# A change to a kernel

A Trainium2 kernel in raw Bass. Each change is traced through the code before it is run; then its result is given, and at the end why.

## The inputs

From the reference program:

~~~python
kernel_name = 'mk_conv_attn_hybrid_d2_conv_nhwc768_r4_42ea50'
~~~

The reference program's inputs, by name, type and shape:

~~~text
x: float32 [8, 16, 16, 192]
L0_conv_n1_w: float32 [192]
L0_conv_n1_b: float32 [192]
L0_conv_qkv_w: float32 [192, 576]
L0_conv_qkv_b: float32 [576]
L0_conv_proj_w: float32 [192, 192]
L0_conv_proj_b: float32 [192]
L0_conv_rel_pos_h: float32 [27, 16]
L0_conv_rel_pos_w: float32 [27, 16]
L0_conv_n2_w: float32 [192]
L0_conv_n2_b: float32 [192]
L0_conv_lin1_w: float32 [192, 768]
L0_conv_lin1_b: float32 [768]
L0_conv_lin2_w: float32 [768, 192]
L0_conv_lin2_b: float32 [192]
L1_attn_W_qkv: float32 [192, 576]
L1_attn_b_qkv: float32 [576]
L1_attn_W_out: float32 [192, 192]
L1_attn_b_out: float32 [192]
L1_ffn_phi: float32 [4, 256, 192]
L1_ffn_w1: float32 [4, 192, 768]
L1_ffn_b1: float32 [4, 768]
L1_ffn_w2: float32 [4, 768, 192]
L1_ffn_b2: float32 [4, 192]
~~~

## The kernel

This version passes the check below. Parts that the changes do not touch are left out, as marked.

~~~python
from contextlib import ExitStack
import concourse.bass as bass
from concourse import mybir
P = 128
F32 = mybir.dt.float32
F32R = mybir.dt.float32r
BF16 = mybir.dt.bfloat16
ALU = mybir.AluOpType
ACT = mybir.ActivationFunctionType
AX = mybir.AxisListType
B, H, W, D = 8, 16, 16, 192
T = H * W
TT = T // P
PAIRS = B // 2
NT = 2 * TT
N = NT * P
R1 = D - P
MLP = 4 * D
MC = MLP // P
WS, NH, HD = 14, 12, 16
G, HG = 3, 4
HP = NH // 2
HALF = WS // 2
QT = HALF * WS
QR = HALF * W
EW = W - WS
EREAL = 2 * H * EW
EPAD = WS * WS - EW * EW
EKEYS = EREAL + EPAD
UH = 2
MAIN = 2 * NH // UH
UNITS = MAIN + NH // UH
REL_BANKS = (2, 4, 5, 1), (7, 3, 6, 0)
AH, AD = 3, 64
NE, NS = 4, 256
ST = NE * NS // P
CQ, CK, CV = 0, G * P, 2 * G * P
CL1 = CV + D
CA = CL1 + MLP
CAV = CA + 3 * P
CPHI = CA + 3 * D
CW1 = CPHI + NE * NS
WALL = CW1 + NE * MLP
CHUNK = 256
N1, N2, L1B, E1B = 6, 14, 18, 24
NCHUNK = WALL // CHUNK
QKV_CHUNKS = -(-CL1 // CHUNK)
A_CHUNKS = CW1 // CHUNK
VB = 7 * HD
EPS = 1e-5
NEG = -1.0e30
def build(nc, x, xe, wall0, wall1, rel, wp, w2a, w2e, bias_cols, bias_rows, b2r, c_ident, c_keys,
          c_border, c_mask, out):
    with ExitStack() as ctx:
        def sb(name, shape, dt=F32):
            return ctx.enter_context(nc.sbuf_tensor(name, shape, dt))
        def sem(name):
            return ctx.enter_context(nc.semaphore(name))
        xres = sb("xres", [P, B * TT, D])
        ws = sb("ws", [P, 4, CW1], F32R)
        with nc.sbuf_tensor("room", [P, 4 * (WALL - CW1)], F32) as room:
# ... lines 62 to 65 left out
        wproj = sb("wproj", [P, 2, 2, D])
        bcol = sb("bcol", [P, 48])
        brow = sb("brow", [P, 2, D])
        stage = sb("stage", [P, 2, CHUNK])
# ... lines 70 to 77 left out
        AREA = 16640
        area = sb("area", [P, AREA])
        ps = ctx.enter_context(nc.psum_tensor("ps", [P, 8, 512], F32))
        def views(spec):
            got, at = [], 0
            for shape in spec:
                size = 1
                for n in shape:
                    size *= n
                v = area[:, at:at + size]
                if len(shape) == 2:
                    v = v.rearrange("p (a b) -> p a b", b=shape[1])
                elif len(shape) == 3:
                    v = v.rearrange("p (a b c) -> p a b c", b=shape[1], c=shape[2])
                elif len(shape) == 4:
                    v = v.rearrange("p (a b c d) -> p a b c d", b=shape[1], c=shape[2], d=shape[3])
                got.append(v)
                at += size
            assert at <= AREA, at
            return got
        (qs, qb, ka, kae, relt, pp, pt, xedge) = views([
            (2 * HP, T), (2 * HP, EREAL), (HP, 2, T), (HP, 2, EKEYS), (2 * W, 32), (2, 2 * UH, EKEYS), (2, 2, 512), (D,)])
        ve = room[:, 0:NT * HP * VB].rearrange("p (t a c) -> p t a c", a=HP, c=VB)
        vee = room[:, NT * HP * VB:(NT + 3) * HP * VB].rearrange("p (t a c) -> p t a c", a=HP, c=VB)
        den = room[:, (NT + 3) * HP * VB:(NT + 3) * HP * VB + 2 * N].rearrange("p (u n) -> p u n", u=2)
        kc, kec = pt[:, 0, 1, 0:T], pt[:, 1, 0, 0:EKEYS]
        qraw = pp.rearrange("p a b c -> p (a b c)")[:, 0:G * N].rearrange("p (g n) -> p g n", g=G)
        (hT, w2l) = views([(MC, N), (MC, D)])
        (cqk, cq2, cv, cp, cpt, co) = views([(2, N), (2, N), (NT, AH, AD + 1), (2, 3 * P), (2, 3 * P), (NT, D)])
# ... lines 107 to 114 left out
        maskb = sb("maskb", [P, P], BF16)
        ot0, ot1 = area[:, AREA - 2 * N:AREA - N], area[:, AREA - N:AREA]
        ld_x, ld_w, ld_c, ld_l2, ld_w2 = sem("ld_x"), sem("ld_w"), sem("ld_c"), sem("ld_l2"), sem("ld_w2")
        ld_p, ld_e = sem("ld_p"), sem("ld_e")
        setup_dve, setup_pool = sem("setup_dve"), sem("setup_pool")
        dve_own, pool_own = sem("dve_own"), sem("pool_own")
        w_split = sem("w_split")
        ln_mv, ln_rstd, ln_xn = sem("ln_mv"), sem("ln_rstd"), sem("ln_xn")
        ln_tr, ln_tr_e, ln_xt, ln_xt_e, ln_split = sem("ln_tr"), sem("ln_tr_e"), sem("ln_xt"), sem("ln_xt_e"), sem("ln_split")
        a_q, a_k, a_v, a_qraw, a_ka, a_ve, a_kae = (sem(n) for n in ("a_q", "a_k", "a_v", "a_qraw", "a_ka", "a_ve", "a_kae"))
        a_rel, a_qa, a_qw, a_kb, a_qb = (sem(n) for n in ("a_rel", "a_qa", "a_qw", "a_kb", "a_qb"))
        a_s, a_nm, a_p, a_t, a_ptd, a_pta, a_o, a_on = (sem(n) for n in ("a_s", "a_nm", "a_p", "a_t", "a_ptd", "a_pta", "a_o", "a_on"))
        o_tr, o_td, o_ta, o_proj, o_res = (sem(n) for n in ("o_tr", "o_td", "o_ta", "o_proj", "o_res"))
# ... lines 128 to 133 left out
        mm = nc.tensor.matmul
        def product(out_, wcols, xcols, weights_moving=False):
            x0, x1, x2 = xcols
            c0, c1 = wcols
            w_ = ws[:, :, c0:c1] if c0 < CW1 else wx[:, :, c0 - CW1:c1 - CW1]
            pairs = [(w_[:, 0], x0), (w_[:, 1], x0), (w_[:, 0], x1), (w_[:, 2], x2), (w_[0:R1, 3], x2[0:R1])]
            for n, (wp_, xp_) in enumerate(pairs):
                l, r = (xp_, wp_) if weights_moving else (wp_, xp_)
                last = mm(out_, l, r, start=n == 0, stop=n == len(pairs) - 1)
            return last
        def xcols(a, b):
            return [xs[:, k, a:b] for k in range(3)]
        def scols(a, b):
            return [s[:, a:b] for s in slots]
        def loop(eng, body):
            with eng.Fori(0, PAIRS - 1) as it:
                body(it, True)
            body(PAIRS - 1, False)
        a_xw, a_own, c_own, ln_hi = sem("a_xw"), sem("a_own"), sem("c_own"), sem("ln_hi")
        def unit(u):
            if u < MAIN:
                return QR, 2, 2 * QT, u // HP, u % HP
            return P, 1, EKEYS, None, u - MAIN
        def operands(a):
            return a % 2 * G + a // 2
        from_one = dict(pe=(a_v, a_s, b_y, d_st, d_o, d_y, o_proj), dve=(o_res, b_res, a_ptd, a_on, d_res, d_ye, d_ss), act=(b_gelu, d_cte, d_gelu, a_pta))
        def start_counts(eng, name):
            for s_ in from_one[name]:
                eng.sem_inc(s_, 1)
        def slot_cols(t, b, h):
            return t.rearrange("p (e b s) -> p e b s", e=NE, b=2)[:, 2 * h:2 * h + 2, b, :]
        gate = [sem(f"gate_{n}") for n in ("pe", "dve", "pool")]
        def gated(eng, n):
            eng.sem_inc(gate[n], 1)
        def position_terms(copy, b, q):
            got = ps[:, REL_BANKS[b][q], 0:384].rearrange("p (k a x) -> p a k x", k=4, a=2 * G)
            for s in range(2):
                to = qs[:, b * 2 * G:(b + 1) * 2 * G].rearrange("p a (y x) -> p a y x", x=W)
                rows, cols = slice(64 * s, 64 * s + 32), slice(64 * s + 32, 64 * s + 64)
                copy(to[rows, :, 4 * q:4 * q + 4, :], got[rows])
                last = copy(to[cols].rearrange("p a y x -> p a x y")[:, :, 4 * q:4 * q + 4, :], got[cols])
            return last
        block = ctx.enter_context(nc.Block())
        @block.sync
        def _(sp):
            sp.dma_start(xres[:, 0:NT, :], x[0:N].rearrange("(t p) d -> p t d", p=P)).then_inc(ld_x, 16)
            sp.dma_start(xedge, xe[0]).then_inc(ld_x, 16)
            for dst, src in ((ident[:], c_ident), (bcol[:], bias_cols), (brow[:], bias_rows), (kc, c_keys),
                             (kec, c_border), (pt[:, 0, 0, 0:P], c_mask)):
                sp.dma_start(dst, src).then_inc(ld_c, 16)
            sp.dma_start(xres[:, NT:, :], x[N:].rearrange("(t p) d -> p t d", p=P)).then_inc(ld_x, 16)
            for dst, src in ((relt.rearrange("p a b -> p (a b)"), rel.rearrange("p a b -> p (a b)")), (wproj[:], wp)):
                sp.dma_start(dst, src).then_inc(ld_p, 16)
            for n in range(1, PAIRS):
                sp.wait_ge(ln_xn, n)
                sp.dma_start(xedge, xe[n]).then_inc(ld_e, 16)
            sp.wait_ge(o_res, 1 + 2 * PAIRS)
            sp.dma_start(w2l, w2a).then_inc(ld_l2, 16)
            sp.wait_ge(o_res, 1 + 4 * PAIRS)
            sp.dma_start(w2x, w2e).then_inc(ld_w2, 16)
            sp.dma_start(b2row, b2r).then_inc(ld_w2, 16)
            for it in range(PAIRS):
                sp.wait_ge(d_res, 1 + NT * (it + 1))
                sp.dma_start(out[it * N:(it + 1) * N].rearrange("(t p) d -> p t d", p=P),
                             xres[:, it * NT:(it + 1) * NT, :]).then_inc(stored, 16)
            sp.wait_ge(stored, 16 * PAIRS)
        @block.gpsimd
        def _(pool):
            own = [0]
            def step(ins):
                own[0] += 1
                ins.then_inc(pool_own, 1)
            nc.gpsimd.memset(mhalf[:], -0.5).then_inc(setup_pool, 1)
            pool.wait_ge(setup_pool, 1)
            nc.gpsimd.memset(ot1[R1:P, :], 1.0).then_inc(setup_pool, 1)
            pool.wait_ge(setup_pool, 2)
            def norm_scale(f, tiles, k):
                pool.wait_ge(ln_mv, f + 1)
                gated(pool, 2)
                nc.gpsimd.tensor_scalar(rstd[:, 0:tiles], mv[:, 0:tiles, 1], EPS, 1.0, ALU.add, ALU.mult).then_inc(pool_own, 1)
                pool.wait_ge(pool_own, k)
                nc.gpsimd.tensor_tensor(rstd[:, 0:tiles], rstd[:, 0:tiles], mhalf[:, 0:tiles], ALU.pow).then_inc(ln_rstd, 1)
            def split_chunk(c, k):
                pool.wait_ge(ld_w, c * 32 + 32)
                gated(pool, 2)
                to, cols = ws, bass.ds(c * CHUNK, CHUNK)
                if isinstance(c, int) and c >= A_CHUNKS:
                    to, cols = wx, bass.ds(c * CHUNK - CW1, CHUNK)
                nc.gpsimd.tensor_copy(to[:, 0, cols], stage[:, 0, :]).then_inc(pool_own, 1)
                nc.gpsimd.tensor_copy(to[:, 2, cols], stage[:, 1, :]).then_inc(pool_own, 1)
                pool.wait_ge(pool_own, k + 2)
                nc.gpsimd.tensor_tensor(to[:, 1, cols], stage[:, 0, :], to[:, 0, cols].bitcast(F32), ALU.subtract).then_inc(pool_own, 1)
                nc.gpsimd.tensor_tensor(to[0:R1, 3, cols], stage[0:R1, 1, :], to[0:R1, 2, cols].bitcast(F32), ALU.subtract).then_inc(pool_own, 1)
                pool.wait_ge(pool_own, k + 4)
                pool.sem_inc(w_split, 1)
                if isinstance(c, int) and c == NCHUNK - 1:
                    return
                cols2 = bass.ds((c + 1) * CHUNK, CHUNK)
                pool.dma_start(stage[:, 0, :], wall0[:, cols2]).then_inc(ld_w, 16)
                pool.dma_start(stage[:, 1, :], wall1[:, cols2]).then_inc(ld_w, 16)
            pool.dma_start(stage[:, 0, :], wall0[:, 0:CHUNK]).then_inc(ld_w, 16)
            pool.dma_start(stage[:, 1, :], wall1[:, 0:CHUNK]).then_inc(ld_w, 16)
            k = 0
            for c in range(QKV_CHUNKS):
                split_chunk(c, k)
                k += 4
                if c == 0:
                    norm_scale(0, NT + 1, k + 1)
                    k += 1
            k0 = k
            rest = A_CHUNKS - QKV_CHUNKS
            per = rest // (PAIRS - 1)
            assert per * (PAIRS - 1) == rest
            def body(it, nxt, chunks):
                n = 4 * per + 1
                base = it * n + k0
                pool.wait_ge(ln_split, it + 1)
                pool.wait_ge(a_v, 1 + it * 3)
                gated(pool, 2)
                for k in range(3):
# ... lines 254 to 280 left out
            for ph in range(1, 4):
                for n in range(PAIRS):
# ... lines 283 to 285 left out
                    if ph == 1 and n == 0:
                        pool.wait_ge(o_res, 1 + 2 * PAIRS)
                    while chunk < upto:
                        split_chunk(chunk, k1)
# ... lines 290 to 292 left out
        def _(dve):
            V = nc.vector
            start_counts(dve, "dve")
            def tiles_of(n, tiles):
                return [xres[:, n * NT + j, :] for j in range(NT)] + ([xedge] if tiles > NT else [])
            def front_norm(f, n, tiles, used=()):
                xt_ = tiles_of(n, tiles)
                if tiles > NT:
                    dve.wait_ge(ld_e, 16 * n)
                for j in range(tiles):
                    last = V.bn_stats(st6[:, j, :], xt_[j])
                last.then_inc(dve_own, 1)
                dve.wait_ge(dve_own, f + 1)
                gated(dve, 1)
                for j in range(tiles):
                    last = V.bn_aggr(mv[:, j, :], st6[:, j, :])
                last.then_inc(ln_mv, 1)
                dve.wait_ge(ln_rstd, f + 1)
                dve.wait_ge(ln_tr, 2 * f)
                for s_, v_ in used:
                    dve.wait_ge(s_, v_)
                for j in range(tiles):
                    V.tensor_scalar(xn[:, j, 0:D], xt_[j], mv[:, j, 0:1], rstd[:, j:j + 1], ALU.subtract, ALU.mult)
                    last = V.tensor_scalar(xn[:, j, D:256], xt_[j][:, P:D], mv[:, j, 0:1], rstd[:, j:j + 1],
                                           ALU.subtract, ALU.mult)
                last.then_inc(ln_xn, 1)
            def front_split(f, tiles, *used):
                c = tiles * P
                dve.wait_ge(ln_xt, 2 * f + 2)
                if tiles > NT:
                    dve.wait_ge(ln_xt_e, f + 1)
                for s_, v_ in used:
                    dve.wait_ge(s_, v_)
                V.tensor_copy(xs[:, 0, 0:c], xt[:, 0, 0:c])
                V.tensor_copy(xs[:, 2, 0:c], xt[:, 1, 0:c]).then_inc(ln_hi, 1)
                dve.wait_ge(ln_hi, f + 1)
                V.tensor_tensor(xs[:, 1, 0:c], xt[:, 0, 0:c], xs[:, 0, 0:c].bitcast(F32), ALU.subtract)
                V.tensor_tensor(xs[R1:P, 2, 0:c], xt[R1:P, 1, 0:c], xs[R1:P, 2, 0:c].bitcast(F32), ALU.subtract)\
                    .then_inc(ln_split, 1)
            def residual(it, banks, ready, n0, done):
                for b in range(2):
                    dve.wait_ge(ready, 2 * n0 + b + 2)
                    rows = xres[:, bass.ds(it * NT + 2 * b, 2), :]
                    V.tensor_tensor(rows, ps[:, banks[b], 0:2 * D].rearrange("p (t d) -> p t d", d=D), rows,
                                    ALU.add).then_inc(done, 1)
            V.memset(room[:, 0:(NT + 3) * HP * VB], 0.0).then_inc(setup_dve, 1)
            dve.wait_ge(ld_c, 16 * 6)
            dve.wait_ge(setup_dve, 1)
            for v_ in (ve, vee):
                V.memset(v_.rearrange("p t a (b c) -> p (t a) b c", c=HD)[:, :, 2:7:4, :], 1.0)
            def heads(v_):
                return v_.rearrange("p a (b c) -> p a b c", c=HD)[:, :, 0:5:4, :]
            for s in range(3):
                rows = slice(EREAL, P) if s < 2 else slice(0, P)
                V.tensor_copy(heads(vee[rows, s]), brow[rows, 0, :].rearrange("p (a b c) -> p a b c", b=2, c=HD))
            V.tensor_scalar(bcol[:, 3:6], bcol[:, 3:6], HD ** -0.5, None, ALU.mult)
            V.tensor_scalar(bcol[:, 10:12], bcol[:, 10:12], AD ** -0.5, None, ALU.mult)
            V.tensor_copy(maskb[:], pt[:, 0, 0, 0:P])
            V.tensor_copy(identb[:], ident[:]).then_inc(setup_dve, 1)
            V.tensor_copy(kae.rearrange("p a i t -> p (a i) t"), kec.unsqueeze(1).broadcast_to([P, 2 * HP, EKEYS]))
            V.tensor_copy(ka.rearrange("p a i t -> p (a i) t"), kc.unsqueeze(1).broadcast_to([P, 2 * HP, T])).then_inc(setup_dve, 1)
            dve.wait_ge(setup_dve, 3)
            for a in range(HP):
                for r in (0, 1):
                    src = slice(32 * (2 * (a // G) + r), 32 * (2 * (a // G) + r) + HD)
                    last = V.tensor_scalar(kae[64 * r:64 * r + HD, a, :, EREAL:EKEYS],
                                           kec[src, EREAL:EKEYS].unsqueeze(1).broadcast_to([HD, 2, EPAD]),
                                           bcol[src, 3 + a % G:4 + a % G], None, ALU.add)
            last.then_inc(setup_dve, 1)
            dve.wait_ge(ld_x, 48)
            front_norm(0, 0, NT + 1)
            front_split(0, NT + 1)
            dve.wait_ge(setup_dve, 4)
            def body_a(it, nxt):
                for g in (0, 2):
                    dve.wait_ge(a_k, it * G + g + 1)
# ... lines 369 to 388 left out
                for u in range(UNITS + 2):
# ... lines 390 to 405 left out
                    if u >= 2:
# ... lines 407 to 417 left out
                        else:
# ... lines 419 to 423 left out
                            V.tensor_tensor(d3[:, :, WS * W:T], p3[:, :, EREAL // 2:EREAL], n3[:, :, EREAL // 2:EREAL],
                                            ALU.mult).then_inc(a_on, 1)
                    if u == 8:
                        front_norm(*((it + 1, it + 1, NT + 1) if nxt else (PAIRS, 0, NT)), [(ln_tr_e, it + 1)])
                    if u == 14:
                        front_split(it + 1, NT + 1 if nxt else NT, (a_v, 3 * it + 4))
                residual(it, (3, 4), o_proj, it, o_res)
            loop(dve, body_a)
            def body_b(it, nxt):
                front_norm(it + (PAIRS + 1), it + 1 if nxt else 0, NT)
                front_split(it + (PAIRS + 1), NT, (b_h, MC * it + MC))
                residual(it, (4, 5), b_y, it, b_res)
            loop(dve, body_b)
            dve.wait_ge(b_res, 1 + 2 * PAIRS)
            V.memset(cv.rearrange("p a b c -> p (a b c)"), 1.0).then_inc(setup_dve, 1)
            dve.wait_ge(setup_dve, 5)
            def body_c(it, nxt):
                for b in range(2):
                    dve.wait_ge(c_v, it * 2 + b + 1)
                    for t in range(2):
                        last = V.tensor_tensor(cv[:, 2 * b + t, :, 0:AD],
                                               ps[:, 3 + b, t * D:t * D + D].rearrange("p (h c) -> p h c", c=AD),
                                               brow[:, 1, :].rearrange("p (h c) -> p h c", c=AD), ALU.add)
                    last.then_inc(c_ve, 1)
                n = 2 * AH
                base = it * n
                for u in range(n + 2):
                    if u < n:
                        dve.wait_ge(c_s, base + u + 1)
                        if u >= 2:
                            dve.wait_ge(c_p, base + u - 1)
                        V.reduce_max(nm[:, u % 2, 0:1], ps[:, u % 2, 0:P], AX.X, negate=True)
                        V.reduce_max(nm[:, u % 2, 1:2], ps[:, u % 2, P:3 * P], AX.X, negate=True).then_inc(c_nm, 1)
                    if u >= 2:
                        v = u - 2
                        b, h = v // AH, v % AH
                        dve.wait_ge(c_o, base + v + 1)
                        po = ps[:, 5 + v % 2, 0:2 * (AD + 1)].rearrange("p (t c) -> p t c", c=AD + 1)
                        V.reciprocal(rs[:, v % 2, 0:2], po[:, :, AD]).then_inc(c_own, 1)
                        dve.wait_ge(c_own, base + v + 1)
                        V.tensor_tensor(co[:, 2 * b:2 * b + 2, AD * h:AD * h + AD], po[:, :, 0:AD],
                                        rs[:, v % 2, 0:2].unsqueeze(2).broadcast_to([P, 2, AD]), ALU.mult).then_inc(c_on, 1)
                    if u == 3:
                        front_norm(it + (2 * PAIRS + 1), it + 1 if nxt else 0, NT)
                    if u == 6:
                        front_split(it + (2 * PAIRS + 1), NT, (c_v, 2 * it + 2))
                dve.wait_ge(o_tr, it + 1)
                V.tensor_copy(ot1[0:R1, :], ps[0:R1, 1, :]).then_inc(o_td, 1)
                residual(it, (2, 3), o_proj, it + PAIRS, o_res)
# ... lines 473 to 524 left out
        def _(act):
            A = nc.scalar
            start_counts(act, "act")
            def front_turned(f, tiles, affine):
                act.wait_ge(ln_split, f)
                for k in range(2):
                    act.wait_ge(ln_tr, 2 * f + k + 1)
                    sc = dict(scale=bcol[:, affine + k:affine + k + 1], bias=bcol[:, affine + 2 + k:affine + 3 + k]) if affine else {}
                    A.activation(xt[:, k, 0:N], ps[:, 7, :], ACT.Identity, **sc).then_inc(ln_xt, 1)
                if tiles > NT:
                    act.wait_ge(ln_tr_e, f + 1)
                    for k in range(2):
                        sc = dict(scale=bcol[:, affine + k:affine + k + 1], bias=bcol[:, affine + 2 + k:affine + 3 + k])
                        last = A.activation(xt[:, k, N:N + P], ps[:, 7, k * P:k * P + P], ACT.Identity, **sc)
                    last.then_inc(ln_xt_e, 1)
            act.wait_ge(ld_c, 16 * 6)
            front_turned(0, NT + 1, N1)
            def body_a(it, nxt):
                for g in range(G):
                    act.wait_ge(a_q, it * G + g + 1)
                    A.activation(qraw[:, g, :], ps[:, g, :], ACT.Identity, bias=bcol[:, g:g + 1]).then_inc(a_qraw, 1)
                act.wait_ge(a_k, it * G + 2)
                for r in range(HG):
                    last = A.activation(ka[64 * (r % 2):64 * (r % 2) + HD, r // 2 * G + 1].rearrange("p i t -> p (i t)"),
                                        ps[32 * r:32 * r + HD, 4, :], ACT.Identity, scale=HD ** -0.5,
                                        bias=bcol[32 * r:32 * r + HD, 4:5])
                last.then_inc(a_kb, 1)
                for q in range(4):
                    act.wait_ge(a_rel, it * 4 + q + 1)
                    position_terms(A.copy, 0, q).then_inc(a_qa, 1)
                base = it * UNITS
                for u in range(UNITS + 1):
                    if u >= 1:
                        rows, parts, keys, i, h = unit(u - 1)
                        half, wide = keys // 2, UH * parts * rows
                        act.wait_ge(a_t, base + u)
                        if u >= 3:
                            act.wait_ge(a_o, base + u - 2)
                        A.activation(pt[0:half, (u - 1) % 2, 1, 0:wide], ps[0:half, 5, 0:wide], ACT.Copy)\
                            .then_inc(a_pta, 1)
                    if u < UNITS:
                        rows, parts, keys, i, h = unit(u)
                        act.wait_ge(a_nm, base + u + 1)
                        for k in range(UH * parts):
                            c0 = k % parts * keys
                            last = A.activation(pp[0:rows, u % 2, k, 0:keys],
                                                ps[0:rows, UH * (u % 2) + k // parts, c0:c0 + keys],
                                                ACT.Exp, bias=nm[0:rows, u % 2, k:k + 1])
                        last.then_inc(a_p, 1)
                    if u == 11:
                        front_turned(it + 1, *((NT + 1, N1) if nxt else (NT, N2)))
            loop(act, body_a)
            act.wait_ge(o_res, 1 + 2 * PAIRS)
            def body_b(it, nxt):
                act.wait_ge(b_y, 1 + it * 2)
                for m in range(MC):
                    act.wait_ge(b_h, it * MC + m + 1)
                    A.activation(hT[:, m, :], ps[:, m % 4, :], ACT.Gelu, bias=bcol[:, L1B + m:L1B + m + 1]).then_inc(b_gelu, 1)
                front_turned(it + (PAIRS + 1), NT, N2 if nxt else 0)
            loop(act, body_b)
            def body_c(it, nxt):
                act.wait_ge(c_qk, it * 3 + 1)
                A.activation(cqk[:, 0, :], ps[:, 0, :], ACT.Identity, scale=AD ** -0.5, bias=bcol[:, 10:11])
                act.wait_ge(c_qk, it * 3 + 2)
                A.activation(cqk[:, 1, :], ps[:, 1, :], ACT.Identity, bias=bcol[:, 12:13])
                act.wait_ge(c_qk, it * 3 + 3)
                A.activation(cq2[0:AD, 0, :], ps[0:AD, 2, :], ACT.Identity, scale=AD ** -0.5, bias=bcol[0:AD, 11:12])
                A.activation(cq2[0:AD, 1, :], ps[AD:P, 2, :], ACT.Identity, bias=bcol[AD:P, 13:14]).then_inc(c_qt, 1)
                n = 2 * AH
                base = it * n
                for u in range(n + 1):
                    if u >= 1:
                        act.wait_ge(c_t, base + u)
                        if u >= 3:
                            act.wait_ge(c_o, base + u - 2)
                        A.activation(cpt[:, (u - 1) % 2, :], ps[:, 3 + (u - 1) % 2, 0:3 * P], ACT.Copy).then_inc(c_pt, 1)
                    if u < n:
                        act.wait_ge(c_nm, base + u + 1)
                        A.activation(cp[:, u % 2, 0:P], ps[:, u % 2, 0:P], ACT.Exp, bias=nm[:, u % 2, 0:1])
                        A.activation(cp[:, u % 2, P:3 * P], ps[:, u % 2, P:3 * P], ACT.Exp, bias=nm[:, u % 2, 1:2]).then_inc(c_p, 1)
                    if u == 5:
                        front_turned(it + (2 * PAIRS + 1), NT, 0)
                act.wait_ge(o_tr, it + 1)
                A.activation(ot0[:], ps[:, 0, :], ACT.Copy).then_inc(o_ta, 1)
# ... lines 609 to 652 left out
        def _(pe):
            tr = nc.tensor.transpose
            start_counts(pe, "pe")
            def front_turn(f, tiles, *free):
                pe.wait_ge(ln_xn, f + 1)
                pe.wait_ge(ln_xt, 2 * f)
                for s_, v_ in free:
                    pe.wait_ge(s_, v_)
                for k in range(2):
                    if k:
                        pe.wait_ge(ln_xt, 2 * f + 1)
                    for j in range(NT):
                        last = tr(ps[:, 7, j * P:j * P + P], xn[:, j, k * P:k * P + P], ident[:])
                    last.then_inc(ln_tr, 1)
                if tiles > NT:
                    pe.wait_ge(ln_xt, 2 * f + 2)
                    for k in range(2):
                        last = tr(ps[:, 7, k * P:k * P + P], xn[:, NT, k * P:k * P + P], ident[:])
                    last.then_inc(ln_tr_e, 1)
            pe.wait_ge(ld_c, 16 * 6)
            front_turn(0, NT + 1)
            pe.wait_ge(ld_p, 32)
            pe.wait_ge(w_split, QKV_CHUNKS)
            def scores_full(u, i, h):
                for t in range(2):
                    for k in range(UH):
                        q = slice(64 * k, 64 * k + 64)
                        keys = ka[q, operands(h), i, :].rearrange("p (y x) -> p y x", x=W)[:, 0:WS, 0:WS]
                        last = mm(ps[0:QR, UH * (u % 2) + k, 2 * QT * t:2 * QT * t + 2 * QT],
                                  qs[q, 2 * operands(h) + i, QR * t:QR * t + QR], keys, start=True, stop=True)
                return last
            def scores_border(u, h):
                for i in range(2):
                    for k in range(UH):
                        q = slice(64 * k, 64 * k + 64)
                        last = mm(ps[64 * i:64 * i + 64, UH * (u % 2) + k, 0:EKEYS],
                                  qb[q, 2 * operands(h) + i, :], kae[q, operands(h), i, :], start=True, stop=True)
                return last
            def body_a(it, nxt):
                pe.wait_ge(ln_split, it + 1)
                pe.wait_ge(o_res, 1 + it * 2)
                for g in range(G):
                    product(ps[:, g, :], (CQ + g * P, CQ + g * P + P), xcols(0, N)).then_inc(a_q, 1)
                for g in range(G):
                    product(ps[:, 3 + g, :], (CK + g * P, CK + g * P + P), xcols(0, N)).then_inc(a_k, 1)
                for i in range(2):
                    if i:
                        pe.wait_ge(a_qraw, it * G + 1)
                    pe.wait_ge(a_xw, it * 3 + 3)
# ... lines 702 to 706 left out
                pe.wait_ge(a_qraw, it * G + 2)
                product(ps[:, 1, 0:D], (CV, CV + D), xcols(N, N + P), True).then_inc(a_v, 1)
                pe.wait_ge(a_qraw, it * G + 3)
                gated(pe, 0)
                q4 = qraw.rearrange("p g (i t) -> p (g i) t", i=2)
                for step in range(4):
# ... lines 713 to 722 left out
                    for k in range(4):
                        at = 4 * step + k
                        for cols in range(2):
                            for r in range(HG):
                                q, to = slice(32 * r, 32 * r + 32), 64 * (r % 2) + 32 * cols
                                rows = q4[q].rearrange("p a (y x) -> p a y x", x=W)
                                last = mm(ps[to:to + 32, REL_BANKS[r // 2][step], 96 * k:96 * k + 96],
                                          relt[q, W * cols + at, :], rows[:, :, :, at] if cols else rows[:, :, at, :],
                                          start=True, stop=True)
                    last.then_inc(a_rel, 1)
                base = it * UNITS
                for u in range(UNITS + 2):
# ... lines 735 to 755 left out
                                last = tr(ps[0:half, 4 + k, n * rows:n * rows + rows],
                                          pp[0:rows, v % 2, n, k * half:k * half + half], ident[0:rows, 0:rows])
                        last.then_inc(a_t, 1)
                    if u >= 2:
                        v = u - 2
                        rows, parts, keys, i, h = unit(v)
                        pe.wait_ge(a_ptd, 1 + base + v + 1)
# ... lines 763 to 778 left out
                        last.then_inc(a_o, 1)
                    if u == 11:
                        front_turn(it + 1, NT + 1 if nxt else NT, (ln_xt_e, it + 1))
                pe.wait_ge(a_on, 1 + base + UNITS)
                project(0, (3, 4))
            def project(which, banks):
                for j in range(NT):
                    dst = ps[:, banks[j // 2], (j % 2) * D:(j % 2) * D + D]
                    mm(dst, ot0[:, j * P:j * P + P], wproj[:, which, 0, :], start=True, stop=False)
                    last = mm(dst, ot1[0:R1 + 1, j * P:j * P + P], wproj[0:R1 + 1, which, 1, :], start=False, stop=True)
                    if j % 2:
                        last.then_inc(o_proj, 1)
            pe.wait_ge(setup_pool, 2)
            pe.wait_ge(setup_dve, 4)
            loop(pe, body_a)
            pe.wait_ge(w_split, A_CHUNKS)
            pe.wait_ge(o_res, 1 + 2 * PAIRS)
            def body_b(it, nxt):
                pe.wait_ge(ln_split, it + (PAIRS + 1))
                for m in range(MC):
                    pe.wait_ge(b_gelu, 1 + it * MC + max(0, m - 3))
                    product(ps[:, m % 4, :], (CL1 + m * P, CL1 + m * P + P), xcols(0, N)).then_inc(b_h, 1)
                front_turn(it + (PAIRS + 1), NT)
                pe.wait_ge(ld_l2, 16)
                pe.wait_ge(b_gelu, 1 + it * MC + MC)
                pe.wait_ge(b_res, 1 + it * 2)
                for j in range(NT):
                    dst = ps[:, 4 + j // 2, (j % 2) * D:(j % 2) * D + D]
                    mm(dst, ot1[96:97, 0:P], wproj[96:97, 0, 1, :], start=True, stop=False)
                    for m in range(MC):
                        last = mm(dst, hT[:, m, j * P:j * P + P], w2l[:, m, :], start=False, stop=m == MC - 1)
                    if j % 2:
                        last.then_inc(b_y, 1)
# ... lines 812 to 874 left out
            def body_d(it, nxt):
# ... lines 876 to 914 left out
                                          dd[b][:, j, 512 * h:512 * h + 512], start=j == 0, stop=j == 1)
                        last.then_inc(d_st, 1)
                pe.wait_ge(ld_w2, 32)
                pe.wait_ge(w_split, NCHUNK)
                pe.wait_ge(d_ss, 1 + it * 4 + 4)
                for e in range(NE):
                    for m in range(MC):
# ... lines 922 to 943 left out
INPUTS = ("x", "xe", "wall0", "wall1", "rel", "wp", "w2a", "w2e", "bias_cols", "bias_rows", "b2r", "c_ident", "c_keys",
# ... lines 945 to 951 left out
    def spread(w):
        out = np.zeros((w.shape[0], G, HG, 32), f)
        out[..., 0:HD] = w.reshape(-1, G, HG, HD)
        return out.reshape(w.shape[0], G * P)
    qkv, aq = v["c_qkv_w"], v["a_W_qkv"]
    wall = np.concatenate([
        spread(qkv[:, 0:D]), spread(qkv[:, D:2 * D]), qkv[:, 2 * D:], v["c_lin1_w"],
        aq[:, 0:P], aq[:, D:D + P], aq[:, P:D], aq[:, D + P:2 * D], aq[:, 2 * D:],
        v["f_phi"].reshape(NE * NS, D).T, v["f_w1"].transpose(1, 0, 2).reshape(D, NE * MLP)], 1)
    rel = np.zeros((HG, 32, 2, W, 32), f)
# ... lines 962 to 968 left out
    wp = np.zeros((P, 2, 2, D), f)
    for n, (w, b) in enumerate(((v["c_proj_w"], v["c_proj_b"]), (v["a_W_out"], v["a_b_out"]))):
        wp[:, n, 0], wp[0:R1, n, 1], wp[R1, n, 1] = w[0:P], w[P:], b
    wp[96, 0, 1] = v["c_lin2_b"]
    cols = np.zeros((P, 48), f)
# ... lines 974 to 977 left out
    for at, w, b in ((N1, v["c_n1_w"], v["c_n1_b"]), (N2, v["c_n2_w"], v["c_n2_b"])):
# ... lines 979 to 983 left out
    rows = np.concatenate([cb[None, 2 * D:], ab[None, 2 * D:], v["f_b2"]])
    def key(y, xx, y0=0, y1=0, x0=0, x1=0):
        got = np.zeros((2, 64), f)
        got[:, HD + y % WS] = got[:, 32 + HD + xx % WS] = 1
        got[:, 30], got[:, 31], got[:, 62], got[:, 63] = y0 * NEG, y1 * NEG, x0 * NEG, x1 * NEG
        return got.reshape(P)
    def real(y, xx):
        if y < WS and xx < WS:
            return key(y, xx)
        return key(y, xx, y0=y >= WS, y1=y < WS, x0=xx >= WS, x1=xx < WS)
# ... lines 994 to 999 left out
    got = dict(
        x=x.reshape(B * T, D), xe=border.reshape(PAIRS, P, D), wall0=wall[0:P], wall1=np.concatenate([wall[P:], wall[P:]]),
        rel=rel.reshape(P, 2 * W, 32), wp=wp, w2a=v["c_lin2_w"].reshape(MC, P, D).transpose(1, 0, 2),
        w2e=v["f_w2"].reshape(NE * MC, P, D).transpose(1, 0, 2), bias_cols=cols,
        bias_rows=np.broadcast_to(rows[None, 0:2], (P, 2, D)), b2r=np.broadcast_to(rows[None, 2:], (P, NE, D)), c_ident=np.eye(P, dtype=f),
        c_keys=ckeys, c_border=cborder, c_mask=mask)
    return {k: np.ascontiguousarray(a) for k, a in got.items()}
def kernel(**inputs):
    import concourse.bacc as bacc
    from concourse.bass_utils import run_bass_kernel_spmd
    laid = lay_out(inputs)
    nc = bacc.Bacc("TRN2", target_bir_lowering=False, num_devices=1)
    args = {k: nc.dram_tensor("in_" + k, laid[k].shape, F32, kind="ExternalInput").ap() for k in INPUTS}
    out = nc.dram_tensor("out", (B * T, D), F32, kind="ExternalOutput").ap()
    build(nc, **args, out=out)
    r = run_bass_kernel_spmd(nc, [{"in_" + k: laid[k] for k in INPUTS}], core_ids=[0])
    return r.results[0]["out"].reshape(B, H, W, D)
~~~

## The check

Each version is built for the chip and then run in the instruction-level simulator with its race detector on. The run must end, and the outputs must be finite and agree with the reference within bounds. A version can fail by a data race, a semaphore race, a deadlock, NaN or inf, wrong values, a read of memory that it has not written, or a refusal by the build. The simulator fills memory that was never written with NaN and refuses most reads of bytes that still belong to an earlier tile. The race detector takes semaphore waits and drains, with what follows from them, as order. Queue order serves between TensorE's matmuls and transposes, except in the row-tile case below; on another engine it does not order a compute instruction's write after an earlier compute instruction's read, whatever the distance. It also counts as data races, when nothing orders them, two engines on one PSUM bank and 32-partition quadrant, reads included; two matmuls from different row tiles of one tiling mode into one bank and quadrant; and two Pool instructions in which different Q7 cores both read or both write the same 16 partitions, the cores being counted from each operand's start partition. A wait on an engine's compute instruction covers its earlier compute instructions. Most reads of SBUF or PSUM bytes last written under another tensor's name are refused, padding included.

## Change 1, to the kernel above

~~~diff
--- before.py
+++ after.py
@@ -45,6 +45,7 @@
 N1, N2, L1B, E1B = 6, 14, 18, 24
 NCHUNK = WALL // CHUNK
 QKV_CHUNKS = -(-CL1 // CHUNK)
+QKV = QKV_CHUNKS * CHUNK
 A_CHUNKS = CW1 // CHUNK
 VB = 7 * HD
 EPS = 1e-5
@@ -95,11 +96,14 @@
                 at += size
             assert at <= AREA, at
             return got
-        (qs, qb, ka, kae, relt, pp, pt, xedge) = views([
-            (2 * HP, T), (2 * HP, EREAL), (HP, 2, T), (HP, 2, EKEYS), (2 * W, 32), (2, 2 * UH, EKEYS), (2, 2, 512), (D,)])
+        (qs, qb, ka, kae, pp, pt, xedge) = views([
+            (2 * HP, T), (2 * HP, EREAL), (HP, 2, T), (HP, 2, EKEYS), (2, 2 * UH, EKEYS), (2, 2, 512), (D,)])
         ve = room[:, 0:NT * HP * VB].rearrange("p (t a c) -> p t a c", a=HP, c=VB)
         vee = room[:, NT * HP * VB:(NT + 3) * HP * VB].rearrange("p (t a c) -> p t a c", a=HP, c=VB)
         den = room[:, (NT + 3) * HP * VB:(NT + 3) * HP * VB + 2 * N].rearrange("p (u n) -> p u n", u=2)
+        at = (NT + 3) * HP * VB + 2 * N
+        relt = room[:, at:at + 2 * W * P].rearrange("p (a b) -> p a b", b=P)
+        first = pp.rearrange("p a b c -> p (a b c)")[:, 0:2 * QKV].rearrange("p (k c) -> p k c", k=2)
         kc, kec = pt[:, 0, 1, 0:T], pt[:, 1, 0, 0:EKEYS]
         qraw = pp.rearrange("p a b c -> p (a b c)")[:, 0:G * N].rearrange("p (g n) -> p g n", g=G)
         (hT, w2l) = views([(MC, N), (MC, D)])
@@ -115,10 +119,10 @@
         maskb = sb("maskb", [P, P], BF16)
         ot0, ot1 = area[:, AREA - 2 * N:AREA - N], area[:, AREA - N:AREA]
         ld_x, ld_w, ld_c, ld_l2, ld_w2 = sem("ld_x"), sem("ld_w"), sem("ld_c"), sem("ld_l2"), sem("ld_w2")
-        ld_p, ld_e = sem("ld_p"), sem("ld_e")
-        setup_dve, setup_pool = sem("setup_dve"), sem("setup_pool")
+        ld_p, ld_e, ld_q, ld_r = sem("ld_p"), sem("ld_e"), sem("ld_q"), sem("ld_r")
+        setup_dve, setup_pool, setup_act = sem("setup_dve"), sem("setup_pool"), sem("setup_act")
         dve_own, pool_own = sem("dve_own"), sem("pool_own")
-        w_split = sem("w_split")
+        w_split, q_hi, q_lo = sem("w_split"), sem("q_hi"), sem("q_lo")
         ln_mv, ln_rstd, ln_xn = sem("ln_mv"), sem("ln_rstd"), sem("ln_xn")
         ln_tr, ln_tr_e, ln_xt, ln_xt_e, ln_split = sem("ln_tr"), sem("ln_tr_e"), sem("ln_xt"), sem("ln_xt_e"), sem("ln_split")
         a_q, a_k, a_v, a_qraw, a_ka, a_ve, a_kae = (sem(n) for n in ("a_q", "a_k", "a_v", "a_qraw", "a_ka", "a_ve", "a_kae"))
@@ -165,25 +169,30 @@
         gate = [sem(f"gate_{n}") for n in ("pe", "dve", "pool")]
         def gated(eng, n):
             eng.sem_inc(gate[n], 1)
-        def position_terms(copy, b, q):
-            got = ps[:, REL_BANKS[b][q], 0:384].rearrange("p (k a x) -> p a k x", k=4, a=2 * G)
-            for s in range(2):
-                to = qs[:, b * 2 * G:(b + 1) * 2 * G].rearrange("p a (y x) -> p a y x", x=W)
-                rows, cols = slice(64 * s, 64 * s + 32), slice(64 * s + 32, 64 * s + 64)
-                copy(to[rows, :, 4 * q:4 * q + 4, :], got[rows])
-                last = copy(to[cols].rearrange("p a y x -> p a x y")[:, :, 4 * q:4 * q + 4, :], got[cols])
+        def position_terms(copy, cols, q):
+            got = ps[:, REL_BANKS[cols][q], 0:384].rearrange("p (k a x) -> p a k x", k=4, a=2 * G)
+            for r in range(HG):
+                rows = slice(64 * (r % 2) + 32 * cols, 64 * (r % 2) + 32 * cols + 32)
+                to = qs[rows, r // 2 * 2 * G:(r // 2 + 1) * 2 * G].rearrange("p a (y x) -> p a y x", x=W)
+                to = to.rearrange("p a y x -> p a x y") if cols else to
+                last = copy(to[:, :, 4 * q:4 * q + 4, :], got[32 * r:32 * r + 32])
             return last
         block = ctx.enter_context(nc.Block())
         @block.sync
         def _(sp):
             sp.dma_start(xres[:, 0:NT, :], x[0:N].rearrange("(t p) d -> p t d", p=P)).then_inc(ld_x, 16)
             sp.dma_start(xedge, xe[0]).then_inc(ld_x, 16)
+            for k, wall in enumerate((wall0, wall1)):
+                sp.dma_start(first[:, k], wall[:, 0:QKV]).then_inc(ld_q, 16)
             for dst, src in ((ident[:], c_ident), (bcol[:], bias_cols), (brow[:], bias_rows), (kc, c_keys),
                              (kec, c_border), (pt[:, 0, 0, 0:P], c_mask)):
                 sp.dma_start(dst, src).then_inc(ld_c, 16)
-            sp.dma_start(xres[:, NT:, :], x[N:].rearrange("(t p) d -> p t d", p=P)).then_inc(ld_x, 16)
-            for dst, src in ((relt.rearrange("p a b -> p (a b)"), rel.rearrange("p a b -> p (a b)")), (wproj[:], wp)):
-                sp.dma_start(dst, src).then_inc(ld_p, 16)
+            sp.wait_ge(setup_pool, 3)
+            for r in range(HG):
+                q = slice(32 * r, 32 * r + 32)
+                sp.dma_start(relt[q, :, q], rel[q]).then_inc(ld_p, 16)
+            sp.dma_start(xres[:, NT:, :], x[N:].rearrange("(t p) d -> p t d", p=P)).then_inc(ld_r, 16)
+            sp.dma_start(wproj[:], wp).then_inc(ld_r, 16)
             for n in range(1, PAIRS):
                 sp.wait_ge(ln_xn, n)
                 sp.dma_start(xedge, xe[n]).then_inc(ld_e, 16)
@@ -206,7 +215,8 @@
             nc.gpsimd.memset(mhalf[:], -0.5).then_inc(setup_pool, 1)
             pool.wait_ge(setup_pool, 1)
             nc.gpsimd.memset(ot1[R1:P, :], 1.0).then_inc(setup_pool, 1)
-            pool.wait_ge(setup_pool, 2)
+            nc.gpsimd.memset(relt.rearrange("p a b -> p (a b)"), 0.0).then_inc(setup_pool, 1)
+            pool.wait_ge(setup_pool, 3)
             def norm_scale(f, tiles, k):
                 pool.wait_ge(ln_mv, f + 1)
                 gated(pool, 2)
@@ -214,7 +224,7 @@
                 pool.wait_ge(pool_own, k)
                 nc.gpsimd.tensor_tensor(rstd[:, 0:tiles], rstd[:, 0:tiles], mhalf[:, 0:tiles], ALU.pow).then_inc(ln_rstd, 1)
             def split_chunk(c, k):
-                pool.wait_ge(ld_w, c * 32 + 32)
+                pool.wait_ge(ld_w, (c - QKV_CHUNKS) * 32 + 32)
                 gated(pool, 2)
                 to, cols = ws, bass.ds(c * CHUNK, CHUNK)
                 if isinstance(c, int) and c >= A_CHUNKS:
@@ -231,15 +241,10 @@
                 cols2 = bass.ds((c + 1) * CHUNK, CHUNK)
                 pool.dma_start(stage[:, 0, :], wall0[:, cols2]).then_inc(ld_w, 16)
                 pool.dma_start(stage[:, 1, :], wall1[:, cols2]).then_inc(ld_w, 16)
-            pool.dma_start(stage[:, 0, :], wall0[:, 0:CHUNK]).then_inc(ld_w, 16)
-            pool.dma_start(stage[:, 1, :], wall1[:, 0:CHUNK]).then_inc(ld_w, 16)
-            k = 0
-            for c in range(QKV_CHUNKS):
-                split_chunk(c, k)
-                k += 4
-                if c == 0:
-                    norm_scale(0, NT + 1, k + 1)
-                    k += 1
+            norm_scale(0, NT + 1, 1)
+            pool.dma_start(stage[:, 0, :], wall0[:, QKV:QKV + CHUNK]).then_inc(ld_w, 16)
+            pool.dma_start(stage[:, 1, :], wall1[:, QKV:QKV + CHUNK]).then_inc(ld_w, 16)
+            k = 1
             k0 = k
             rest = A_CHUNKS - QKV_CHUNKS
             per = rest // (PAIRS - 1)
@@ -297,6 +302,8 @@
                 return [xres[:, n * NT + j, :] for j in range(NT)] + ([xedge] if tiles > NT else [])
             def front_norm(f, n, tiles, used=()):
                 xt_ = tiles_of(n, tiles)
+                if not isinstance(f, int):
+                    dve.wait_ge(ld_r, 32)
                 if tiles > NT:
                     dve.wait_ge(ld_e, 16 * n)
                 for j in range(tiles):
@@ -335,34 +342,26 @@
                     rows = xres[:, bass.ds(it * NT + 2 * b, 2), :]
                     V.tensor_tensor(rows, ps[:, banks[b], 0:2 * D].rearrange("p (t d) -> p t d", d=D), rows,
                                     ALU.add).then_inc(done, 1)
+            def heads(v_):
+                return v_.rearrange("p a (b c) -> p a b c", c=HD)[:, :, 0:5:4, :]
+            dve.wait_ge(ld_x, 32)
+            front_norm(0, 0, NT + 1)
+            dve.wait_ge(ld_c, 16 * 6)
+            V.tensor_scalar(bcol[:, 3:6], bcol[:, 3:6], HD ** -0.5, None, ALU.mult)
+            V.tensor_scalar(bcol[:, 10:12], bcol[:, 10:12], AD ** -0.5, None, ALU.mult).then_inc(setup_dve, 1)
+            dve.wait_ge(q_hi, 1)
+            V.tensor_tensor(ws[:, 1, 0:QKV], first[:, 0], ws[:, 0, 0:QKV].bitcast(F32), ALU.subtract)
+            V.tensor_tensor(ws[0:R1, 3, 0:QKV], first[0:R1, 1], ws[0:R1, 2, 0:QKV].bitcast(F32), ALU.subtract).then_inc(q_lo, 1)
+            front_split(0, NT + 1)
             V.memset(room[:, 0:(NT + 3) * HP * VB], 0.0).then_inc(setup_dve, 1)
-            dve.wait_ge(ld_c, 16 * 6)
-            dve.wait_ge(setup_dve, 1)
+            dve.wait_ge(setup_dve, 2)
             for v_ in (ve, vee):
                 V.memset(v_.rearrange("p t a (b c) -> p (t a) b c", c=HD)[:, :, 2:7:4, :], 1.0)
-            def heads(v_):
-                return v_.rearrange("p a (b c) -> p a b c", c=HD)[:, :, 0:5:4, :]
             for s in range(3):
                 rows = slice(EREAL, P) if s < 2 else slice(0, P)
                 V.tensor_copy(heads(vee[rows, s]), brow[rows, 0, :].rearrange("p (a b c) -> p a b c", b=2, c=HD))
-            V.tensor_scalar(bcol[:, 3:6], bcol[:, 3:6], HD ** -0.5, None, ALU.mult)
-            V.tensor_scalar(bcol[:, 10:12], bcol[:, 10:12], AD ** -0.5, None, ALU.mult)
             V.tensor_copy(maskb[:], pt[:, 0, 0, 0:P])
             V.tensor_copy(identb[:], ident[:]).then_inc(setup_dve, 1)
-            V.tensor_copy(kae.rearrange("p a i t -> p (a i) t"), kec.unsqueeze(1).broadcast_to([P, 2 * HP, EKEYS]))
-            V.tensor_copy(ka.rearrange("p a i t -> p (a i) t"), kc.unsqueeze(1).broadcast_to([P, 2 * HP, T])).then_inc(setup_dve, 1)
-            dve.wait_ge(setup_dve, 3)
-            for a in range(HP):
-                for r in (0, 1):
-                    src = slice(32 * (2 * (a // G) + r), 32 * (2 * (a // G) + r) + HD)
-                    last = V.tensor_scalar(kae[64 * r:64 * r + HD, a, :, EREAL:EKEYS],
-                                           kec[src, EREAL:EKEYS].unsqueeze(1).broadcast_to([HD, 2, EPAD]),
-                                           bcol[src, 3 + a % G:4 + a % G], None, ALU.add)
-            last.then_inc(setup_dve, 1)
-            dve.wait_ge(ld_x, 48)
-            front_norm(0, 0, NT + 1)
-            front_split(0, NT + 1)
-            dve.wait_ge(setup_dve, 4)
             def body_a(it, nxt):
                 for g in (0, 2):
                     dve.wait_ge(a_k, it * G + g + 1)
@@ -427,7 +426,7 @@
                         front_norm(*((it + 1, it + 1, NT + 1) if nxt else (PAIRS, 0, NT)), [(ln_tr_e, it + 1)])
                     if u == 14:
                         front_split(it + 1, NT + 1 if nxt else NT, (a_v, 3 * it + 4))
-                residual(it, (3, 4), o_proj, it, o_res)
+                residual(it, (6, 7), o_proj, it, o_res)
             loop(dve, body_a)
             def body_b(it, nxt):
                 front_norm(it + (PAIRS + 1), it + 1 if nxt else 0, NT)
@@ -436,7 +435,7 @@
             loop(dve, body_b)
             dve.wait_ge(b_res, 1 + 2 * PAIRS)
             V.memset(cv.rearrange("p a b c -> p (a b c)"), 1.0).then_inc(setup_dve, 1)
-            dve.wait_ge(setup_dve, 5)
+            dve.wait_ge(setup_dve, 4)
             def body_c(it, nxt):
                 for b in range(2):
                     dve.wait_ge(c_v, it * 2 + b + 1)
@@ -537,8 +536,23 @@
                         sc = dict(scale=bcol[:, affine + k:affine + k + 1], bias=bcol[:, affine + 2 + k:affine + 3 + k])
                         last = A.activation(xt[:, k, N:N + P], ps[:, 7, k * P:k * P + P], ACT.Identity, **sc)
                     last.then_inc(ln_xt_e, 1)
+            act.wait_ge(ld_q, 32)
+            for k in range(2):
+                last = A.copy(ws[:, 2 * k, 0:QKV], first[:, k])
+            last.then_inc(q_hi, 1)
             act.wait_ge(ld_c, 16 * 6)
+            A.copy(ka.rearrange("p a i t -> p (a i) t"), kc.unsqueeze(1).broadcast_to([P, 2 * HP, T])).then_inc(setup_act, 1)
             front_turned(0, NT + 1, N1)
+            A.copy(kae.rearrange("p a i t -> p (a i) t"), kec.unsqueeze(1).broadcast_to([P, 2 * HP, EKEYS])).then_inc(setup_act, 1)
+            act.wait_ge(setup_act, 2)
+            act.wait_ge(setup_dve, 1)
+            for a in range(HP):
+                for r in (0, 1):
+                    src = slice(32 * (2 * (a // G) + r), 32 * (2 * (a // G) + r) + HD)
+                    last = A.activation(kae[64 * r:64 * r + HD, a, :, EREAL:EKEYS],
+                                        kec[src, EREAL:EKEYS].unsqueeze(1).broadcast_to([HD, 2, EPAD]), ACT.Identity,
+                                        bias=bcol[src, 3 + a % G:4 + a % G])
+            last.then_inc(setup_act, 1)
             def body_a(it, nxt):
                 for g in range(G):
                     act.wait_ge(a_q, it * G + g + 1)
@@ -671,8 +685,9 @@
                     last.then_inc(ln_tr_e, 1)
             pe.wait_ge(ld_c, 16 * 6)
             front_turn(0, NT + 1)
-            pe.wait_ge(ld_p, 32)
-            pe.wait_ge(w_split, QKV_CHUNKS)
+            pe.wait_ge(ld_p, 16 * HG)
+            pe.wait_ge(q_hi, 1)
+            pe.wait_ge(q_lo, 1)
             def scores_full(u, i, h):
                 for t in range(2):
                     for k in range(UH):
@@ -688,13 +703,12 @@
                         last = mm(ps[64 * i:64 * i + 64, UH * (u % 2) + k, 0:EKEYS],
                                   qb[q, 2 * operands(h) + i, :], kae[q, operands(h), i, :], start=True, stop=True)
                 return last
+            def queries(g):
+                product(ps[:, g, :], (CQ + g * P, CQ + g * P + P), xcols(0, N)).then_inc(a_q, 1)
             def body_a(it, nxt):
-                pe.wait_ge(ln_split, it + 1)
-                pe.wait_ge(o_res, 1 + it * 2)
-                for g in range(G):
-                    product(ps[:, g, :], (CQ + g * P, CQ + g * P + P), xcols(0, N)).then_inc(a_q, 1)
                 for g in range(G):
                     product(ps[:, 3 + g, :], (CK + g * P, CK + g * P + P), xcols(0, N)).then_inc(a_k, 1)
+                pe.wait_ge(o_res, 1 + it * 2)
                 for i in range(2):
                     if i:
                         pe.wait_ge(a_qraw, it * G + 1)
@@ -723,12 +737,9 @@
                     for k in range(4):
                         at = 4 * step + k
                         for cols in range(2):
-                            for r in range(HG):
-                                q, to = slice(32 * r, 32 * r + 32), 64 * (r % 2) + 32 * cols
-                                rows = q4[q].rearrange("p a (y x) -> p a y x", x=W)
-                                last = mm(ps[to:to + 32, REL_BANKS[r // 2][step], 96 * k:96 * k + 96],
-                                          relt[q, W * cols + at, :], rows[:, :, :, at] if cols else rows[:, :, at, :],
-                                          start=True, stop=True)
+                            rows = q4.rearrange("p a (y x) -> p a y x", x=W)
+                            last = mm(ps[:, REL_BANKS[cols][step], 96 * k:96 * k + 96], relt[:, W * cols + at, :],
+                                      rows[:, :, :, at] if cols else rows[:, :, at, :], start=True, stop=True)
                     last.then_inc(a_rel, 1)
                 base = it * UNITS
                 for u in range(UNITS + 2):
@@ -756,6 +767,10 @@
                                 last = tr(ps[0:half, 4 + k, n * rows:n * rows + rows],
                                           pp[0:rows, v % 2, n, k * half:k * half + half], ident[0:rows, 0:rows])
                         last.then_inc(a_t, 1)
+                    if nxt and u >= UNITS:
+                        if u == UNITS:
+                            pe.wait_ge(ln_split, it + 2)
+                        queries(u - UNITS)
                     if u >= 2:
                         v = u - 2
                         rows, parts, keys, i, h = unit(v)
@@ -779,8 +794,10 @@
                         last.then_inc(a_o, 1)
                     if u == 11:
                         front_turn(it + 1, NT + 1 if nxt else NT, (ln_xt_e, it + 1))
+                if nxt:
+                    queries(2)
                 pe.wait_ge(a_on, 1 + base + UNITS)
-                project(0, (3, 4))
+                project(0, (6, 7))
             def project(which, banks):
                 for j in range(NT):
                     dst = ps[:, banks[j // 2], (j % 2) * D:(j % 2) * D + D]
@@ -788,10 +805,15 @@
                     last = mm(dst, ot1[0:R1 + 1, j * P:j * P + P], wproj[0:R1 + 1, which, 1, :], start=False, stop=True)
                     if j % 2:
                         last.then_inc(o_proj, 1)
-            pe.wait_ge(setup_pool, 2)
-            pe.wait_ge(setup_dve, 4)
+            pe.wait_ge(ln_split, 1)
+            for g in range(G):
+                queries(g)
+            pe.wait_ge(setup_pool, 3)
+            pe.wait_ge(setup_dve, 3)
+            pe.wait_ge(setup_act, 3)
+            pe.wait_ge(ld_r, 32)
             loop(pe, body_a)
-            pe.wait_ge(w_split, A_CHUNKS)
+            pe.wait_ge(w_split, A_CHUNKS - QKV_CHUNKS)
             pe.wait_ge(o_res, 1 + 2 * PAIRS)
             def body_b(it, nxt):
                 pe.wait_ge(ln_split, it + (PAIRS + 1))
@@ -915,7 +937,7 @@
                                           dd[b][:, j, 512 * h:512 * h + 512], start=j == 0, stop=j == 1)
                         last.then_inc(d_st, 1)
                 pe.wait_ge(ld_w2, 32)
-                pe.wait_ge(w_split, NCHUNK)
+                pe.wait_ge(w_split, NCHUNK - QKV_CHUNKS)
                 pe.wait_ge(d_ss, 1 + it * 4 + 4)
                 for e in range(NE):
                     for m in range(MC):
~~~

### Trace

1. Hunks in order.
- `QKV = QKV_CHUNKS * CHUNK`: CL1 = 768 + 192 = 960, QKV_CHUNKS = 4, QKV = 1024.
- `relt` leaves `area` for `room`, shape (32, 128). `first` is a new view on `pp`, 2 × 1024.
- New semaphores ld_q, ld_r, setup_act, q_hi, q_lo.
- `position_terms`: bank chosen by `cols`, four 32-partition copies.
- SP: loads `first` (ld_q), four diagonal blocks of `relt` (ld_p) behind setup_pool 3, and the rest of `xres` and `wproj` (ld_r).
- Pool: memset of `relt`, ld_w counts shifted by 4 chunks, first four splits removed, k = 1.
- DVE: ld_r wait in `front_norm`, setup reordered, low halves of `ws`, residual banks (6, 7), setup_dve 5 → 4.
- ACT: high halves of `ws`, `ka` and `kae` setup.
- PE: new waits, `queries` pulled into the previous trip, o_res wait moved below the K products, full-width rel matmuls, `project` to (6, 7), w_split counts.

2. Space. pp = 2·4·256 = 2048 floats (EREAL 64 + EPAD 192 = EKEYS 256), and `first` needs 2048, so it fits exactly. `room` holds 4·3072 = 12288 floats. at = 7·6·112 + 1024 = 5728, and 5728 + 4096 = 9824 fits. `area` use shrinks by 1024.

3. `relt`. Pool's memset increments setup_pool to 3, SP waits for 3, four DMAs raise ld_p to 64, and PE waits `16 * HG` = 64. Can setup_pool 3 be met early? There are three increments in all, so 3 means all of them. The two memsets without a wait between them write `area` partitions 64–127 and `room` partitions 0–127. The rule counts different Q7 cores writing the same 16 partitions, with cores counted from each operand's start partition. The `ot1[R1:P]` memset starts at partition 64, so cores 0–3 write partitions 64–127. The `relt` memset starts at 0, so cores 4–7 write those same partitions. No wait separates them: `pool.wait_ge(setup_pool, 2)` was replaced by the memset followed by `wait_ge(setup_pool, 3)`. In the passing code, `pool.wait_ge(setup_pool, 1)` stands between the full-width `mhalf` memset and the `ot1` memset. Those are also different tensors, and the wait has no data purpose, which fits this rule. The new pair is two Pool writes of partitions 64–127 by different cores with nothing ordering them. This is a data race by the check's definition, among the first instructions of the run.

4. Is anything else placed between the two memsets? The diff shows them on consecutive lines, `.then_inc(setup_pool, 1)` on each. An increment is not a wait. The Trainium skill, GPSIMD Engine Reference, states that consecutive Pool instructions do not hold the Q7 cores back from one another. The finding stands.

5. `first` against later users of `pp`. ACT reads `first` after ld_q 32 (two DMAs, full count) and increments q_hi. DVE reads it after q_hi and increments q_lo. ACT's `qraw` writes wait a_q, which PE issues after q_hi and q_lo, so both readers are ordered before the overwrite. ACT writing an F32R destination with `A.copy`: the Trainium skill does not say whether this is allowed, so a build refusal stays a small open risk. The subtraction reads `ws[:, 0]` and `ws[0:R1, 2]` after q_hi, which covers both copies.

6. ld_x now has two DMAs and DVE waits 32. ld_r has two DMAs, and both waiters use 32. `front_norm` with a register `f` waits ld_r. The last trip of body_a uses (PAIRS, 0), whose tiles came under ld_x. Later reads follow the earlier wait on the same engine.

7. setup_dve counts: bcol scale → 1, room memset → 2, identb → 3, cv memset → 4. ACT waits 1. Could a different increment supply it? The second comes after `front_split`, behind later DVE waits, and DVE increments arrive in order. PE waits 3 and DVE waits 2 and 4, which agree. `bcol[:, 3:6]` is scaled before ACT's `kae` bias read through setup_dve 1. ACT's earlier `front_turned` reads columns 6–9 only. The room memset ends at float 4704, below `relt` at 5728.

8. `ka` and `kae`. setup_act goes 1, 2, 3. ACT waits 2 before overwriting the pad columns, and PE waits 3 before the loop. DVE's body_a writes `ka` after a_k, which PE produces after setup_act 3, so the removed `dve.wait_ge(setup_dve, 4)` is replaced through that chain. `kc`, `kec` and the mask in `pt` are overwritten only after a_t, later than PE's waits on setup_act 3 and setup_dve 3.

9. Start-up deadlock? Pool `norm_scale(0)` waits ln_mv 1, DVE needs ld_x only, then ln_rstd. SP's wait on setup_pool 3 comes after the ld_x, ld_q and ld_c loads. ACT: ld_q, copies, ld_c, `front_turned`. PE `front_turn(0)` needs ln_xn and ln_xt. DVE's q_hi wait is met by ACT's first work. No cycle appears. pool_own: `norm_scale` increments once and waits 1, and k0 = 1 continues the count. ld_w: chunk 4 waits 32, matching the two first loads. w_split: A_CHUNKS = 3328/256 = 13, so 9 splits, per = 3, and the waits 9 and 25 − 4 = 21 agree.

10. PSUM for early queries. UNITS = 18. At u = 18 `queries(0)` writes bank 0, last holding the scores of unit 16. The transposes of v = 17 at that u read `pp` written by ACT's Exp, so they need a_p, but those waits are in left-out lines. Bank 1 at u = 19 and bank 2 afterwards held units 16 and 17 under the same cover. ACT's `qraw` write of the next trip overwrites `pp`, and it waits a_q, which follows PE's last transposes in queue order.

11. K products now precede the o_res wait and write banks 3, 4, 5. `project` and `residual` moved to 6, 7, so the residual read no longer collides. Banks 4 and 5 were read by the pt copies, covered by the a_ptd wait before the last output matmuls; the matching ACT wait is left out. Whether banks 6 and 7 are free at `project` depends on the left-out output matmuls; a_on covers DVE's reads.

12. Rel terms. `relt` is block diagonal with zeros from the memset, so output partitions 32r hold head r, in bank REL_BANKS[cols][step]. The copies move got[32r:32r+32] to rows 64(r%2) + 32·cols of group r//2, the same placement as before. ACT now writes the cols = 0 rows of both groups, and DVE's call is left out, so the waits on the `qs` readers cannot be confirmed.

13. Weighing. Counts, space and values close on printed lines. The certain fault is step 3: the `ot1[R1:P]` and `relt` memsets on Pool, with different start partitions and no wait between them, on every schedule and at the very start. The F32R copy on ACT would be met earlier, at build, but nothing shows it to be refused. The forecast is a data race.

Verdict before the run: it fails with a data race (chance of passing: 22 in 100).

### Result

The version failed with a data race.

~~~text
RaceCondition: Serialization hazard (Pool instruction with Q7 core 0 writing SBUF partitions 64-79 then Pool instruction with Q7 core 4 writing SBUF partitions 64-79): the earlier instruction is Pool instruction #6 and engine Pool is only synchronized with Pool instructions through #5 when the current instruction issues; two Q7 cores both reading, or both writing, the same 16 SBUF partitions at the same time can corrupt data and hang the Pool engine (seen on trn2 hardware). Make the Pool engine wait for the earlier instruction's completion before it issues the current one.
Earlier instruction:
I-93 :  PL Memset wait:S[setup_pool]>=1 out=[dt.float32@area_set+1081088:[[16640, 64], [1, 512]]] mode=Const constant=1065353216  update:S[setup_pool]++1
Current instruction:
I-94 :  PL Memset out=[dt.float32@room_set+5728:[[12288, 128], [1, 4096]]] mode=Const constant=0  update:S[setup_pool]++1
~~~

## Trying a fix

Step 3 found it. I-93 is the `ot1[R1:P, :]` memset, starting at partition 64, so core 0 writes 64-79. I-94 is the `relt` memset at `room_set+5728`, starting at 0, so core 4 writes them too. Only `setup_pool` 2 between them is missing.

~~~diff
--- before.py
+++ after.py
@@ -216,4 +216,5 @@
             pool.wait_ge(setup_pool, 1)
             nc.gpsimd.memset(ot1[R1:P, :], 1.0).then_inc(setup_pool, 1)
+            pool.wait_ge(setup_pool, 2)
             nc.gpsimd.memset(relt.rearrange("p a b -> p (a b)"), 0.0).then_inc(setup_pool, 1)
             pool.wait_ge(setup_pool, 3)
~~~

The second increment belongs to the `ot1` memset, so the `relt` memset starts only after its completion. The total stays 3, as SP and PE expect, and Pool waits only on itself, so no deadlock arises. The other printed Pool pairs start at partition 0. What the early stop may hide is the left-out DVE call of `position_terms`, waits around `qs`, and the new bank use. Passing looks more likely than not. Chance of passing: 73 in 100.

The patched version passed the check.

The run confirms that the added wait removes the reported hazard and that the forecast's doubts hid no second fault under this check; the patched version was not run on a chip. It cures the fault, giving up only the overlap of the two memsets and keeping the rest of the change. "The other printed Pool pairs start at partition 0" is false: the `mhalf` and `ot1` memsets start at 0 and 64, but `pool.wait_ge(setup_pool, 1)` already separates them. No other place needs mending.

## Why change 1 failed

The rule comes from the check and the message: two Pool instructions in which different Q7 cores both read or both write the same 16 partitions need a wait or an explicit drain between them, even on different tensors. Here both write. Before the change, `pool.wait_ge(setup_pool, 1)` before the `ot1` memset and `pool.wait_ge(setup_pool, 2)` after it kept it apart from its neighbours.

The message reports corruption and hangs seen on trn2, so harm on a chip is likely (not run).

The trace in hindsight. Step 3 decided it, and step 4 confirmed that no wait intervenes.

Step 13's "at the very start" fits the printed code: the two are the second and third Pool memsets, with only the `mhalf` memset and a wait before them. What else the message's Pool numbering counts is not printed. The counts 2048, 5728, 9824, 9 and 21 hold.

Steps 10, 11 and 12 rested on left-out lines, and so did step 8's claim that `kec` and the mask are overwritten only after a_t, since the printed ACT writes reach only `kc`. The patched version differs by one wait and keeps all that code, so those doubts and step 5's F32R `A.copy` doubt close for the build and simulator only. No second fault showed.

To carry over. When a Pool instruction is added beside another whose operand starts at a different partition, count the Q7 cores from each operand's start partition. Where different cores both read or both write the same 16 partitions, check that a wait that covers the earlier one's completion, or an explicit drain, stands between them, even when the tensors differ.
